# A change to a kernel

A Trainium2 kernel in Tile for eight cores. Each change is traced through the code before it is run; then its result is given, and at the end why.

## The inputs

From the reference program:

~~~python
kernel_name = 'mk_conv_preact_d1_conv_nhwc16_r2_6c1e6b'
_drawn_inputs = setup_float32
def setup_float32(seed: int=0):
    np.random.seed(seed)
    _w = jnp.asarray
    def _rec_inputs():
        import jax
        import jax.numpy as jnp
        _gk = jax.random.key(0)
        x = -0.0002928 + 1 * jax.random.normal(jax.random.fold_in(_gk, 1), (8, 256, 32, 16), jnp.float32)
        return x
    x = _rec_inputs()
    def _L0_conv_setup():
        import jax, jax.numpy as jnp
        import numpy as np
        B, S, C_IN, M = (8, 256, 32, 16)
        C_OUT, N_HEADS = (32, 8)
        C_H = C_OUT * N_HEADS
        def _mv_linear(x, W, b):
            return jnp.einsum('oc,bscm->bsom', W, x) + b[None, None, :, None]
        key = jax.random.key(0)
        ks = jax.random.split(key, 9)
        scale = 0.02
        return {'x': jax.random.normal(ks[0], (B, S, C_IN, M), dtype=jnp.float32), 'Wq': jax.random.normal(ks[1], (C_H, C_IN), dtype=jnp.float32) * scale, 'bq': jnp.zeros((C_H,), dtype=jnp.float32), 'Wk': jax.random.normal(ks[2], (C_H, C_IN), dtype=jnp.float32) * scale, 'bk': jnp.zeros((C_H,), dtype=jnp.float32), 'Wv': jax.random.normal(ks[3], (C_H, C_IN), dtype=jnp.float32) * scale, 'bv': jnp.zeros((C_H,), dtype=jnp.float32), 'Wo': jax.random.normal(ks[4], (C_OUT, C_H), dtype=jnp.float32) * scale, 'bo': jnp.zeros((C_OUT,), dtype=jnp.float32)}
    _L0_conv_all = _L0_conv_setup()
    _L0_conv_in = {k: v for k, v in _L0_conv_all.items() if k in ('Wq', 'bq', 'Wk', 'bk', 'Wv', 'bv', 'Wo', 'bo')}
    del _L0_conv_all
    return {'x': x, 'L0_conv_Wq': _L0_conv_in['Wq'], 'L0_conv_bq': _L0_conv_in['bq'], 'L0_conv_Wk': _L0_conv_in['Wk'], 'L0_conv_bk': _L0_conv_in['bk'], 'L0_conv_Wv': _L0_conv_in['Wv'], 'L0_conv_bv': _L0_conv_in['bv'], 'L0_conv_Wo': _L0_conv_in['Wo'], 'L0_conv_bo': _L0_conv_in['bo']}
def setup_float32(seed=0):
    import zlib
    import numpy as np
    out = dict(_drawn_inputs(seed))
    spreads = {'L0_conv_bq': (0.0, 0.388),
     'L0_conv_bk': (0.0, 0.338),
     'L0_conv_bv': (0.0, 0.1),
     'L0_conv_bo': (0.0, 0.1)}
    factors = {'L0_conv_Wq': 8.0, 'L0_conv_Wk': 3.111}
    for name, (base, spread) in spreads.items():
        noise = np.random.default_rng([zlib.crc32(name.encode()), seed]).standard_normal(out[name].shape)
        drawn = base * np.exp(spread * noise) if base else spread * noise
        out[name] = jnp.asarray(drawn.astype(out[name].dtype))
    for name, factor in factors.items():
        out[name] = (out[name] * factor).astype(out[name].dtype)
    return out
def setup_inputs():
    return {k: jnp.asarray(v).astype(jnp.bfloat16) for k, v in setup_float32(0).items()}
~~~

## The kernel

This version passes the check below.

~~~python
from contextlib import ExitStack
import concourse.bass as bass
import concourse.tile as tile
from concourse import mybir
from concourse.libnrt import PhysicalAddress
from concourse.masks import make_identity
from concourse.replica_groups import get_dma_mask_from_physical, logical_to_physical_core_id
BF = mybir.dt.bfloat16
F32 = mybir.dt.float32
I32 = mybir.dt.int32
ALU = mybir.AluOpType
ACT = mybir.ActivationFunctionType
AX = mybir.AxisListType
ENG = mybir.EngineType
EPS = 1e-5
ORDER = """
sum0 sq0 dupk sum1 sq1 dupq st0s st1s msq0 sq2 wqt cen0 v0 wkt sq3 sum23 gra0 av0 wqT1 msq1 cen1 wkT
v1 stat23 sq6 gmm0 av1 wqT0 va23 gra1 tmm0 vb23.D sq7 vc23.D gmm1 wot tev0.A vd23.P sum47 tmm1 pow23
sq4 qk0a sq5 wotc.D qk0b max0a tev1.A qk1 n2.P max0b stat47 exp0a qk2 n3.D va47 exp0b max1 vb47.P
gram2 qk3 vc47.P gm2 vd47.P exp1 max2 pow47 tm2 xt0 max3 te2.A xe0.D n6.P exp2 qk4 n4.D r0.D qk5
n5.D n7.P max4 exp3 gram4 qk6 gm4 max5 cs0 exp4 gram6 r1.P tm4 max6 qk7 exp5 gm6 dupv te4.D cs1 xt2
exp6 csc0 max7 qk8 wos0.P tm6 xe2.D r2.P exp7 max8 wf0 qk9 wb0 qk10 te6.A open r3.D max9 cs2 exp8
fin0 cs3 max10 xt4 exp9 csc1 qk11 y0 wos1.P xe4.D qk12 max11 send0 exp10 wf1 r4.D wb1 cs4 max12
exp11 fin1 qk13 y1 rcvx0 qk14 wos2.D exp12 ilx0.P r5.D max13 wf2 cs5 qk15 wos3.D exp13 wb2 max14
fin2 rcvy0 wf3 stx0 xt6 send1 wb3 ily0.A y2 send2 rcvx1 r6.D max15 rcvy1 cs6 ilx1.P exp14 fin3 sty0
ily1.D wos4.D sty1 exp15 y3 wf4 ra7 xe6.D rcvx2 csa7 stx1 send3 wb4 il2.A fin4 rb7 wos5.D y4 csb7
wf5 rcvx3 wos6.D send4 wb5 st2 wf6 il3.D fin5 wb6 y5 send5 st3 fin6 il4.A y6 send6 ila5.D ilb5.A st4
ila6.D ilb6.A sta6 stb6
"""
def input_shard_spec():
    return {"x": (None, None, None, ("core_a", "core_b", "hbm"))}
class CopyOnAct:
    def __init__(self, nc):
        self.tensor_copy = nc.scalar.copy
def kernel(tc, ins, outs):
    nc = tc.nc
    x, out = ins["x"], outs[0]
    Wq, Wk, Wv, Wo = (ins["L0_conv_W" + k] for k in "qkvo")
    bq, bk, bv, bo = (ins["L0_conv_b" + k] for k in "qkvo")
    NB = 8
    groups = [(0, 2, (0, 1)), (2, 4, (0, 1)), (4, 5, (0, 1)), (5, 6, (0, 1)), (6, 7, (0, 1)), (7, 8, (0,)), (7, 8, (1,))]
    lo_of, hi_of, ms_of = zip(*groups)
    group_of = {(b, m): gi for gi, (lo, hi, ms) in enumerate(groups) for b in range(lo, hi) for m in ms}
    width = [(hi - lo) * len(ms) for lo, hi, ms in groups]
    with (
        tc.sbuf_pool(name="const", bufs=1) as cp,
        tc.sbuf_pool(name="work", bufs=2) as wp,
        tc.psum_pool(name="pqk", bufs=4) as pqk,
        tc.psum_pool(name="pg", bufs=1) as ppg,
        tc.psum_pool(name="pt", bufs=1) as ppt,
        tc.psum_pool(name="pc", bufs=2) as ppc,
        tc.manual_schedule(engines={ENG.PE, ENG.Activation, ENG.DVE, ENG.Pool, ENG.SP}),
        ExitStack() as stack,
    ):
        x_sb = cp.tile([128, NB, 2, 64], BF, name="x_sb")
        xv = x.rearrange("b (p s) c m -> p b (s c m)", p=128)
        x_dst = x_sb[:].rearrange("p b s f -> p b (s f)")
        wq_in = cp.tile([128, 2, 32], BF, name="wq_in")
        wk_in = cp.tile([128, 2, 32], BF, name="wk_in")
        wv_in = cp.tile([128, 2, 32], BF, name="wv_in")
        wo_in = cp.tile([32, 256], BF, name="wo_in")
        bv_in = cp.tile([128, 2], BF, name="bv_in")
        bo_own = cp.tile([66, 2, 32], BF, name="bo_own")
        warm = cp.tile([1, 2], F32, name="warm")
        wview = lambda w: w.rearrange("(h p) c -> p h c", h=2)
        rows = lambda v, n: v[None, :].to_broadcast([n, 256])
        nc.vector.memset(warm[:], 0.0)
        wkT = cp.tile([66, 256], BF, name="wkT")
        wqT = cp.tile([66, 2, 256], BF, name="wqT")
        blank = cp.tile([128, 512 * max(width)], BF, name="blank")
        nc.vector.memset(wqT[64:66], 0.0)
        nc.vector.memset(bo_own[:], 0.0)
        nc.scalar.activation(out=warm[:, 1:2], in_=warm[:, 0:1], func=ACT.Exp)
        nc.sync.dma_start(out=x_dst[:, 0:2], in_=xv[:, 0:2])
        nc.sync.dma_start(out=wk_in[:], in_=wview(Wk))
        nc.sync.dma_start(out=wq_in[:], in_=wview(Wq))
        nc.sync.dma_start(out=x_dst[:, 2:4], in_=xv[:, 2:4])
        nc.sync.dma_start(out=wkT[64:66], in_=rows(bk, 2))
        nc.sync.dma_start(out=x_dst[:, 4:8], in_=xv[:, 4:8])
        for m in range(2):
            nc.sync.dma_start(out=wqT[64 + m : 65 + m, m], in_=rows(bq, 1))
        nc.sync.dma_start(out=wv_in[:], in_=wview(Wv))
        nc.sync.dma_start(out=wo_in[:], in_=Wo[:, :])
        nc.sync.dma_start(out=bv_in[:], in_=bv.rearrange("(h p) -> p h", h=2))
        for m in range(2):
            nc.sync.dma_start(out=bo_own[64 + m : 65 + m, m], in_=bo[None, :])
        par = cp.tile([66, 66], I32, name="par")
        nc.gpsimd.iota(par[:], pattern=[[1, 66]], base=0, channel_multiplier=1)
        ident = cp.tile([128, 128], BF, name="ident")
        make_identity(nc, ident[:])
        nc.gpsimd.memset(blank[:].bitcast(F32), 0.0)
        avg = cp.tile([128, 128], F32, name="avg")
        nc.vector.memset(avg[:], 1.0 / 16384.0)
        xc = cp.tile([128, NB, 2, 66], BF, name="xc")
        nc.vector.memset(xc[:, :, :, 64:66], 1.0)
        par2 = cp.tile([66, 66], I32, name="par2")
        nc.vector.tensor_scalar(par2[:], par[:], 1, None, op0=ALU.bitwise_and)
        mask = cp.tile([66, 66], F32, name="mask")
        nc.vector.tensor_scalar(mask[:], par2[:], -1.0, 1.0, op0=ALU.mult, op1=ALU.add)
        mone = cp.tile([128, 4], F32, name="mone")
        nc.vector.memset(mone[:], -1.0)
        mhalf = cp.tile([128, NB], F32, name="mhalf")
        nc.vector.memset(mhalf[:], -0.5)
        avs = [cp.tile([66, 1], F32, name=f"av{b}") for b in range(2)]
        for t in avs:
            nc.vector.memset(t[64:66], 1.0)
        y_all = [cp.tile([128, 8, 64 * w], BF, name=f"y_all{gi}") for gi, w in enumerate(width)]
        for t, w in zip(y_all, width):
            nc.sync.dma_start(out=t[:].rearrange("p r f -> p (r f)"), in_=blank[:, 0 : 512 * w])
        junk = cp.tile([128, NB, 128], BF, name="junk")
        st = cp.tile([128, 2, NB], F32, name="st")
        rstd = cp.tile([128, NB], F32, name="rstd")
        v0s = [cp.tile([128, 1], F32, name=f"v0_{b}") for b in range(2)]
        def squares(b):
            nc.scalar.activation(
                out=junk[:, b], in_=x_sb[:, b].rearrange("p s f -> p (s f)"), func=ACT.Square,
                accum_out=st[:, 1, b : b + 1],
            )
        def row_sums(lo, hi):
            nc.vector.tensor_reduce(
                out=st[:, 0, lo:hi], in_=x_sb[:, lo:hi].rearrange("p b s f -> p b (s f)"), axis=AX.X, op=ALU.add
            )
        def stats_pe(lo, hi):
            ps = ppc.tile([128, 2, hi - lo], F32, name="pc")
            nc.tensor.matmul(ps[:], avg[:], st[:, :, lo:hi], start=True, stop=True)
            return ps
        def dup(w_in, w2):
            for h in range(2):
                nc.gpsimd.tensor_copy(
                    out=w2[:, h, 0:64].rearrange("p (c m) -> p c m", m=2),
                    in_=w_in[:, h].unsqueeze(2).to_broadcast([128, 32, 2]),
                )
        def dup_v():
            for m in range(2):
                nc.gpsimd.tensor_copy(out=wv2[:, :, m, m:64:2], in_=wv_in[:])
                nc.gpsimd.tensor_copy(out=wv2[:, :, m, 64 + m], in_=bv_in[:])
        wk2 = cp.tile([128, 2, 64], BF, name="wk2")
        wq2 = cp.tile([128, 2, 64], BF, name="wq2")
        def weight_T(w2):
            ps = pqk.tile([64, 256], BF, name="qk")
            for h in range(2):
                nc.tensor.transpose(ps[:, h * 128 : (h + 1) * 128], w2[:, h, :], ident[:])
            return ps[:]
        wv2 = cp.tile([128, 2, 2, 66], BF, name="wv2")
        nc.gpsimd.memset(wv2[:], 0.0)
        woT = cp.tile([128, 2, 32], BF, name="woT")
        t_sbs, xcTs, pgs, gms, pts, ptxs, stash = {}, {}, {}, {}, {}, {}, {}
        def centre(b, M):
            nc.vector.tensor_scalar(xc[:, b, :, 0:64], x_sb[:, b], M, None, op0=ALU.subtract)
        def normalize(b, eng):
            eng.tensor_scalar(
                xc[:, b, :, 0:64], x_sb[:, b], ms[:, 0, b : b + 1], rstd[:, b : b + 1],
                op0=ALU.subtract, op1=ALU.mult,
            )
        def gram1(pg, i, b):
            for s in range(2):
                a = xc[:, b, s, :]
                nc.tensor.matmul(pg[:, i], a, a, start=(s == 0), stop=(s == 1))
        def gram(b0):
            pg = ppg.tile([66, 2, 66], F32, name="pg")
            for i in range(2):
                gram1(pg, i, b0 + i)
            pgs[b0] = pg
        def gm_stage(b0):
            gm = wp.tile([66, 2, 66], BF, name="gm")
            nc.vector.tensor_tensor(
                out=gm[:], in0=pgs[b0][:], in1=mask[:].unsqueeze(1).to_broadcast([66, 2, 66]), op=ALU.mult
            )
            gms[b0] = gm
        def tm_stage(b0):
            pts[b0] = ppt.tile([66, 2, 256], F32, name="pt")
            for i in range(2):
                nc.tensor.matmul(pts[b0][:, i], gms[b0][:, i], wkT[:], start=True, stop=True)
        def t_evac(b0, eng):
            pt = pts[b0]
            t_sb = wp.tile([66, 2, 256], BF, name="t_sb", bufs=3)
            eng.tensor_copy(out=t_sb[:], in_=pt[:])
            for i in range(2):
                t_sbs[b0 + i] = t_sb[:, i]
        def xcT_pe(b0):
            ptx = ppg.tile([66, 2, 2, 128], BF, name="pg")
            for i in range(2):
                for s in range(2):
                    nc.tensor.transpose(ptx[:, i, s], xc[:, b0 + i, s, :], ident[:])
            ptxs[b0] = ptx
        def xcT_evac(b0, eng):
            xcT = wp.tile([66, 2, 2, 128], BF, name="xcT", bufs=4)
            if b0 == 0:
                for i in range(2):
                    if eng is nc.vector:
                        eng.tensor_scalar(xcT[:, i], ptxs[0][:, i], avs[i][:], None, op0=ALU.mult)
                    else:
                        nc.scalar.activation(out=xcT[:, i], in_=ptxs[0][:, i], func=ACT.Copy, scale=avs[i][:])
            else:
                eng.tensor_copy(out=xcT[:], in_=ptxs[b0][:])
            for i in range(2):
                xcTs[b0 + i] = xcT[:, i]
        def wo_transpose():
            stash["wot"] = ps = ppc.tile([128, 2, 32], BF, name="pc")
            wo_v = wo_in[:].rearrange("o (h p) -> o h p", h=2)
            for h in range(2):
                nc.tensor.transpose(ps[:, h], wo_v[:, h], ident[0:32, 0:32])
        ms = cp.tile([128, 2, NB], F32, name="ms")
        sq = cp.tile([128, NB], F32, name="sq")
        vv = cp.tile([128, NB], F32, name="vv")
        def var_a(ps, lo, hi):
            nc.vector.tensor_copy(out=ms[:, :, lo:hi], in_=ps[:])
        def var_b(lo, hi, eng):
            eng.tensor_tensor(out=sq[:, lo:hi], in0=ms[:, 0, lo:hi], in1=ms[:, 0, lo:hi], op=ALU.mult)
        def var_c(lo, hi, eng):
            eng.tensor_tensor(out=vv[:, lo:hi], in0=ms[:, 1, lo:hi], in1=sq[:, lo:hi], op=ALU.subtract)
        def var_d(lo, hi, eng):
            eng.tensor_scalar(vv[:, lo:hi], vv[:, lo:hi], 0.0, EPS, op0=ALU.max, op1=ALU.add)
        def rstd_of(lo, hi):
            nc.gpsimd.tensor_tensor(out=rstd[:, lo:hi], in0=vv[:, lo:hi], in1=mhalf[:, lo:hi], op=ALU.pow)
        qks, nms, es, rss = {}, {}, {}, {}
        def qk_stage(u):
            b, m = divmod(u, 2)
            qk = pqk.tile([128, 2, 256], F32, name="qk")
            dst = [qk[:, h] for h in range(2)]
            qks[u] = [(qk, 2), dst]
            for h in range(2):
                nc.tensor.matmul(
                    dst[h], wqT[:, m, h * 128 : (h + 1) * 128], t_sbs[b], start=True, stop=True
                )
        def max_half(u, i):
            qk, w = qks[u][i]
            nm = wp.tile([128, w], F32, name=f"nm{w}", bufs=4)
            nc.vector.tensor_reduce(out=nm[:], in_=qk[:], axis=AX.X, op=ALU.max, negate=True)
            nms.setdefault(u, []).extend(nm[:, i : i + 1] for i in range(w))
        def max_stage(u):
            max_half(u, 0)
        def exp_half(u, h):
            b, m = divmod(u, 2)
            j = 2 * m + h
            if j == 0:
                es[b] = wp.tile([128, 4, 256], BF, name="e", bufs=3)
                rss[b] = wp.tile([128, 4], F32, name="rs", bufs=3)
            nc.scalar.activation(
                out=es[b][:, j], in_=qks[u][-1][h], func=ACT.Exp, bias=nms[u][h],
                accum_out=rss[b][:, j : j + 1],
            )
        def exp_stage(u):
            for h in range(2):
                exp_half(u, h)
        pcs, woss, wbs, rs, cs_sbs = {}, {}, {}, {}, {}
        def r_stage(b, ms=(0, 1), eng=nc.vector):
            n = 2 * len(ms)
            rt = wp.tile([128, n], BF, name=f"r{n}")
            with nc.allow_low_precision("softmax weights feed a bf16 matmul"):
                if eng is nc.vector:
                    eng.reciprocal(out=rt[:], in_=rss[b][:, 2 * ms[0] : 2 * ms[0] + n])
                else:
                    eng.tensor_tensor(out=rt[:], in0=rss[b][:], in1=mone[:], op=ALU.pow)
            for m in ms:
                rs[b, m] = rt[:, 2 * (m - ms[0]) : 2 * (m - ms[0]) + 2]
        def colsum_stage(b, ms=(0, 1)):
            gi = group_of[b, ms[0]]
            if gi not in pcs:
                if ms == (1,):
                    pcs[gi] = pqk.tile([128, 512], F32, name="qk")
                else:
                    pcs[gi] = ppc.tile([128, 512], F32, name="pc")
            cs = pcs[gi][:, 0 : 2 * width[gi]].rearrange("p (b m k) -> p b m k", m=len(ms), k=2)
            for i, m in enumerate(ms):
                for k in range(2):
                    for h in range(2):
                        nc.tensor.matmul(
                            cs[:, b - lo_of[gi], i, k : k + 1], es[b][:, 2 * m + h, k * 128 : (k + 1) * 128],
                            rs[b, m][:, h : h + 1], start=(h == 0), stop=(h == 1),
                        )
        def cs_copy(gi):
            cs_sbs[gi] = wp.tile([128, 2 * width[gi]], F32, name="cs_sb")
            nc.vector.tensor_copy(out=cs_sbs[gi][:], in_=pcs[gi][:, 0 : 2 * width[gi]])
        def wos_stage(gi):
            w = width[gi]
            wos = wp.tile([128, w, 2, 32], BF, name=f"wos{w}")
            eng, cs = nc.vector, pcs[gi][:, 0 : 2 * w]
            if gi in cs_sbs:
                eng, cs = nc.gpsimd, cs_sbs[gi][:]
            eng.tensor_tensor(
                out=wos[:],
                in0=woT[:].unsqueeze(1).to_broadcast([128, w, 2, 32]),
                in1=cs.rearrange("p (a k) -> p a k", k=2).unsqueeze(3).to_broadcast([128, w, 2, 32]),
                op=ALU.mult,
            )
            woss[gi] = wos
        def wf_of(gi):
            return pcs[gi][0:66, 16 : 16 + 32 * width[gi]]
        def wf_stage(gi):
            lo, hi, ms = groups[gi]
            wf = wf_of(gi).rearrange("p (b m o) -> p b m o", b=hi - lo, m=len(ms))
            wos = woss[gi][:].rearrange("p (b m) k o -> p b m k o", m=len(ms))
            for i, m in enumerate(ms):
                for k in range(2):
                    nc.tensor.matmul(wf[:, :, i], wv2[:, k, m, :], wos[:, :, i, k], start=(k == 0), stop=(k == 1))
        def wb_stage(gi):
            lo, hi, ms = groups[gi]
            n, k = hi - lo, len(ms)
            wb = wp.tile([66, n, 32, k], BF, name=f"wb{n * k}")
            wf = wf_of(gi).rearrange("p (b m o) -> p b m o", b=n, m=k)
            wbv = wb[:].rearrange("p b o m -> p b m o")
            bias = bo_own[:, ms[0] : ms[0] + k]
            nc.vector.tensor_tensor(
                out=wbv, in0=wf, in1=bias.unsqueeze(1).to_broadcast([66, n, k, 32]), op=ALU.add
            )
            wbs[gi] = wb
        def fin_of(gi):
            n = hi_of[gi] - lo_of[gi]
            return pcs[gi][:, 144 : 144 + 64 * width[gi]].rearrange("p (b s f) -> p b s f", b=n, s=2)
        def fin_stage(gi):
            fin, wb = fin_of(gi), wbs[gi]
            for i in range(hi_of[gi] - lo_of[gi]):
                for s in range(2):
                    nc.tensor.matmul(
                        fin[:, i, s], xcTs[lo_of[gi] + i][:, s], wb[:, i].rearrange("p o m -> p (o m)"),
                        start=True, stop=True,
                    )
        def y_stage(gi):
            lo, hi, ms = groups[gi]
            n = hi - lo
            xs = x_sb[:, lo:hi]
            if len(ms) == 1:
                xs = xs.rearrange("p b s (c m) -> p b s c m", m=2)[:, :, :, :, ms[0]]
            nc.vector.tensor_tensor(
                out=y_all[gi][:, 0].rearrange("p (b s f) -> p b s f", b=n, s=2), in0=fin_of(gi), in1=xs, op=ALU.add
            )
        def open_exchange():
            nonlocal cc
            cc = stack.enter_context(
                tc.collective(
                    replica_groups=[list(range(8))], shared_outs=[t[:] for t in y_all], sems=len(groups) + n_pairs + 1,
                )
            )
        n_pairs = sum(w == 4 for w in width)
        def pieces(gi):
            if width[gi] < 4:
                return [(gi, 0, 64 * width[gi])]
            return [(gi, 0, 128), (len(groups) + gi, 128, 256)]
        def receive(arm, dst, sem, acquire):
            others = [
                logical_to_physical_core_id(arm.logical + k, arm.node_id_4, trn_type="TRN2") for k in range(1, 8)
            ]
            inc = sum(get_dma_mask_from_physical(p, dst).bit_count() for p in others)
            cc.wait_inc(sem, inc, acquire=[acquire])
        def receive_piece(gi, i):
            for arm in tc.SwitchCoreId([ENG.Pool], n=512):
                if arm.logical % 8 == 0:
                    dst = logical_to_physical_core_id(arm.logical, arm.node_id_4, trn_type="TRN2")
                    sem, f0, f1 = pieces(gi)[i]
                    receive(arm, dst, cc.sems[sem], y_all[gi][:, :, f0:f1])
        def send(gi):
            for arm in tc.SwitchCoreId([ENG.Pool], n=512):
                r = arm.logical % 8
                dst = logical_to_physical_core_id(arm.logical - r, arm.node_id_4, trn_type="TRN2")
                if r == 0:
                    if gi == 0:
                        cc.wait_entry_barrier(synchronizes=[t[:] for t in y_all])
                    if gi >= len(groups) - 3:
                        receive(arm, dst, cc.sems[gi], y_all[gi][:])
                else:
                    to = PhysicalAddress.from_phys(dst)
                    mask_to_dst = get_dma_mask_from_physical(arm.pa.phys, dst)
                    for sem, f0, f1 in pieces(gi):
                        cc.remote_dma(
                            y_all[gi][:, r, f0:f1], y_all[gi][:, 0, f0:f1], remote_sem=cc.sems[sem], pid=to.pnc,
                            routing_id=to.rid, dma_engine_mask=mask_to_dst, local_sem=cc.sems[-1],
                        )
                    if gi == len(groups) - 1:
                        cc.wait_inc(
                            cc.sems[-1], (len(groups) + n_pairs) * mask_to_dst.bit_count(),
                            acquire_for_writing=[t[:] for t in y_all], block_collective=True,
                        )
        cc = None
        yos = {}
        parts = {"": (0, 2), "x": (0, 2), "y": (2, 4), "a": (0, 1), "b": (1, 2)}
        def interleave(gi, eng, part):
            lo, hi, ms = groups[gi]
            q0, q1 = parts[part]
            n = 2 * (hi - lo)
            if ms != (1,):
                yos[gi, part] = cp.tile([128, q1 - q0, 32, 8, 2], BF, name=f"yo{gi}{part}")
            yo = yos[group_of[lo, 0], part]
            if len(ms) == 1:
                src = y_all[gi][:].rearrange("p r (q c) -> p q c r", q=n)
                dst = yo[:, :, :, :, ms[0]]
            else:
                src = y_all[gi][:].bitcast(F32).rearrange("p r (q c) -> p q c r", q=n)
                dst = yo[:].rearrange("p q c r m -> p q (c r m)").bitcast(F32).rearrange(
                    "p q (c r) -> p q c r", r=8
                )
            def copy():
                for q in range(q0, q1):
                    eng.tensor_copy(out=dst[:, q - q0], in_=src[:, q])
            if gi >= 2 and eng is not nc.gpsimd:
                copy()
                return
            engine = {id(nc.gpsimd): ENG.Pool, id(nc.vector): ENG.DVE}.get(id(eng), ENG.Activation)
            for arm in tc.SwitchCoreId([engine], n=512):
                if arm.logical % 8 == 0:
                    copy()
        def store(gi, part):
            yo = yos[group_of[lo_of[gi], 0], part]
            q0, q1 = parts[part]
            b = lo_of[gi] + q0 // 2
            for arm in tc.SwitchCoreId([ENG.SP], n=512):
                if arm.logical % 8 == 0:
                    if q1 - q0 == 2:
                        nc.sync.dma_start(
                            out=out[b].rearrange("(p s) c m -> p (s c m)", p=128),
                            in_=yo[:].rearrange("p s c r m -> p (s c r m)"),
                        )
                    else:
                        nc.sync.dma_start(
                            out=out[b].rearrange("(p s) c m -> s p (c m)", s=2)[q0],
                            in_=yo[:].rearrange("p s c r m -> p (s c r m)"),
                        )
        def msq_stage(b):
            stash["msq", b] = msq = cp.tile([128, 1], F32, name=f"msq{b}")
            mean = stash["st", b][:, 0, 0:1]
            nc.vector.tensor_scalar(msq[:], mean, mean, EPS, op0=ALU.mult, op1=ALU.subtract)
        def v_stage(b):
            nc.vector.tensor_scalar(
                v0s[b][:], stash["st", b][:, 1, 0:1], stash["msq", b][:], EPS, op0=ALU.subtract, op1=ALU.max
            )
        def av_stage(b):
            nc.gpsimd.tensor_tensor(
                out=avs[b][0:64], in0=v0s[b][0:64], in1=mhalf[0:64, 0:1], op=ALU.pow
            )
        def gram_first(b):
            stash["pg", b] = pg = ppg.tile([66, 1, 66], F32, name="pg")
            gram1(pg, 0, b)
        def gm_first(b):
            stash["gm", b] = gm = cp.tile([66, 66], BF, name=f"gm0_{b}")
            nc.vector.scalar_tensor_tensor(
                out=gm[:], in0=stash["pg", b][:, 0], scalar=avs[b][:], in1=mask[:], op0=ALU.mult, op1=ALU.mult
            )
        def tm_first(b):
            stash["pt", b] = pt = (ppc if b else ppt).tile([66, 256], F32, name="pc" if b else "pt")
            nc.tensor.matmul(pt[:], stash["gm", b][:], wkT[:], start=True, stop=True)
        def t_first(b, e):
            t0 = cp.tile([66, 256], BF, name=f"t0_{b}")
            if e == "A":
                nc.scalar.activation(out=t0[:], in_=stash["pt", b][:], func=ACT.Copy, scale=avs[b][:])
            else:
                nc.vector.tensor_scalar(t0[:], stash["pt", b][:], avs[b][:], None, op0=ALU.mult)
            t_sbs[b] = t0[:]
        def wq_evac(m):
            nc.scalar.activation(out=wqT[0:64, m], in_=stash["wqt"], func=ACT.Copy, scale=mask[0:64, m : m + 1])
        def qk_half(h):
            half = pqk.tile([128, 1, 256], F32, name="qk")
            qks.setdefault(0, [[]])[-1].append(half[:, 0])
            qks[0].insert(-1, (half, 1))
            nc.tensor.matmul(
                half[:, 0], wqT[:, 0, h * 128 : (h + 1) * 128], t_sbs[0], start=True, stop=True
            )
        copiers = {"A": CopyOnAct(nc), "P": nc.gpsimd, "D": nc.vector}
        on_engine = {}
        todo = dict(
            sum23=lambda: row_sums(2, 4), sum47=lambda: row_sums(4, 8), pow23=lambda: rstd_of(2, 4),
            dupk=lambda: dup(wk_in, wk2), dupq=lambda: dup(wq_in, wq2),
            wkt=lambda: stash.update(wkt=weight_T(wk2)), wqt=lambda: stash.update(wqt=weight_T(wq2)),
            wkT=lambda: nc.scalar.copy(out=wkT[0:64], in_=stash["wkt"]),
            qk0a=lambda: qk_half(0), qk0b=lambda: qk_half(1),
            exp0a=lambda: exp_half(0, 0), exp0b=lambda: exp_half(0, 1),
        )
        for b in range(2):
            todo[f"sum{b}"] = lambda b=b: row_sums(b, b + 1)
            todo[f"st{b}s"] = lambda b=b: stash.update({("st", b): stats_pe(b, b + 1)})
        for lo, hi in ((2, 4), (4, 8)):
            q = f"{lo}{hi - 1}"
            todo["stat" + q] = lambda lo=lo, hi=hi: stash.update({("ms", lo): stats_pe(lo, hi)})
            todo["va" + q] = lambda lo=lo, hi=hi: var_a(stash["ms", lo], lo, hi)
            for name, f in zip("bcd", (var_b, var_c, var_d)):
                on_engine[f"v{name}{q}"] = lambda e, f=f, lo=lo, hi=hi: f(lo, hi, copiers[e])
        for m, letter in enumerate("ab"):
            todo[f"r{letter}7"] = lambda m=m: r_stage(7, (m,))
            todo[f"cs{letter}7"] = lambda m=m: colsum_stage(7, (m,))
        todo["max0a"] = lambda: max_half(0, 0)
        todo["max0b"] = lambda: max_half(0, 1)
        todo["dupv"] = dup_v
        todo["wot"] = wo_transpose
        on_engine["wotc"] = lambda e: copiers[e].tensor_copy(out=woT[:], in_=stash["wot"][:])
        todo["open"] = open_exchange
        todo["pow47"] = lambda: rstd_of(4, 8)
        by_number = dict(
            max=max_stage, exp=exp_stage, qk=qk_stage, gram=gram, gm=gm_stage, tm=tm_stage, xt=xcT_pe,
            cs=colsum_stage, csc=cs_copy, wf=wf_stage, wb=wb_stage, fin=fin_stage,
            y=y_stage, send=send, rcvx=lambda gi: receive_piece(gi, 0), rcvy=lambda gi: receive_piece(gi, 1), sq=squares, msq=msq_stage, v=v_stage, av=av_stage, gra=gram_first,
            gmm=gm_first, tmm=tm_first, wqT=wq_evac, cen=lambda b: centre(b, stash["st", b][:, 0, 0:1]),
        )
        on_engine.update(
            tev=t_first,
            te=lambda b, e: t_evac(b, copiers[e]),
            r=lambda b, e: r_stage(b, eng=copiers[e]),
            wos=lambda gi, e: wos_stage(gi),
            n=lambda b, e: normalize(b, nc.gpsimd if e == "P" else nc.vector),
            xe=lambda b, e: xcT_evac(b, CopyOnAct(nc) if e == "A" else nc.vector),
        )
        for part in parts:
            on_engine["il" + part] = lambda gi, e, part=part: interleave(gi, copiers[e], part)
            by_number["st" + part] = lambda gi, part=part: store(gi, part)
        for word in ORDER.split():
            name, _, e = word.partition(".")
            stage = name.rstrip("0123456789")
            if name in todo:
                todo[name]()
            elif name in on_engine:
                on_engine[name](e)
            elif e:
                on_engine[stage](int(name[len(stage) :]), e)
            else:
                by_number[stage](int(name[len(stage) :]))
~~~

## The check

Each version is built for the chip and then run in the instruction-level simulator with its race detector on. The run must end, and the outputs must be finite and agree with the reference within bounds. A version can fail by a data race, a semaphore race, a deadlock, NaN or inf, wrong values, a read of memory that it has not written, or a refusal by the build. The simulator fills memory that was never written with NaN and refuses most reads of bytes that still belong to an earlier tile. Tile gives a tile its slot at its first write; tiles of one tag take their slots in the order in which the code first writes them, while other ready work may be reordered; a deadlock over slots is found when the kernel is built.

## Change 1, to the kernel above

~~~diff
--- before.py
+++ after.py
@@ -14,18 +14,18 @@
 ENG = mybir.EngineType
 EPS = 1e-5
 ORDER = """
-sum0 sq0 dupk sum1 sq1 dupq st0s st1s msq0 sq2 wqt cen0 v0 wkt sq3 sum23 gra0 av0 wqT1 msq1 cen1 wkT
-v1 stat23 sq6 gmm0 av1 wqT0 va23 gra1 tmm0 vb23.D sq7 vc23.D gmm1 wot tev0.A vd23.P sum47 tmm1 pow23
-sq4 qk0a sq5 wotc.D qk0b max0a tev1.A qk1 n2.P max0b stat47 exp0a qk2 n3.D va47 exp0b max1 vb47.P
-gram2 qk3 vc47.P gm2 vd47.P exp1 max2 pow47 tm2 xt0 max3 te2.A xe0.D n6.P exp2 qk4 n4.D r0.D qk5
-n5.D n7.P max4 exp3 gram4 qk6 gm4 max5 cs0 exp4 gram6 r1.P tm4 max6 qk7 exp5 gm6 dupv te4.D cs1 xt2
-exp6 csc0 max7 qk8 wos0.P tm6 xe2.D r2.P exp7 max8 wf0 qk9 wb0 qk10 te6.A open r3.D max9 cs2 exp8
-fin0 cs3 max10 xt4 exp9 csc1 qk11 y0 wos1.P xe4.D qk12 max11 send0 exp10 wf1 r4.D wb1 cs4 max12
-exp11 fin1 qk13 y1 rcvx0 qk14 wos2.D exp12 ilx0.P r5.D max13 wf2 cs5 qk15 wos3.D exp13 wb2 max14
-fin2 rcvy0 wf3 stx0 xt6 send1 wb3 ily0.A y2 send2 rcvx1 r6.D max15 rcvy1 cs6 ilx1.P exp14 fin3 sty0
-ily1.D wos4.D sty1 exp15 y3 wf4 ra7 xe6.D rcvx2 csa7 stx1 send3 wb4 il2.A fin4 rb7 wos5.D y4 csb7
-wf5 rcvx3 wos6.D send4 wb5 st2 wf6 il3.D fin5 wb6 y5 send5 st3 fin6 il4.A y6 send6 ila5.D ilb5.A st4
-ila6.D ilb6.A sta6 stb6
+sq0 sum0 dupk sum1 sq1 dupq st0s st1s msq0 sq2 wkt cen0 v0 wqt sq3 sum23 gra0 av0 wkT msq1 wqT1 cen1
+v1 stat23 wqT0 gmm0 av1 va23 sq7 gra1 tmm0 vb23.D sq6 vc23.D gmm1 wot tev0.A vd23.P sum47 tmm1 pow23
+sq4 qk0a sq5 wotc.D qk0b max0a tev1.A qk1 n3.P max0b stat47 exp0a qk2 n2.D va47 exp0b max1 vb47.P
+gram2 qk3 vc47.P gm2 vd47.P exp1 max2 pow47 tm2 xt0 max3 te2.A n5.P exp2 n4.D qk4 xe0.D qk5 r0.D
+dupv max4 exp3 gram4 qk6 n7.P gm4 max5 cs0 exp4 tm4 n6.P max6 qk7 exp5 r1.D te4.D cs1 gram6 csc0
+exp6 max7 qk8 wos0.P qk9 gm6 open r2.D exp7 max8 wf0 cs2 xt2 wb0 max9 exp8 fin0 qk10 r3.D y0 send0
+tm6 exp9 xe2.D cs3 max10 qk11 xt4 te6.A csc1 r4.D max11 wos1.P cs4 exp10 qk12 csc2 rcvx0 xe4.D wf1
+ilx0.P max12 qk13 exp11 qk14 wb1 max13 fin1 exp12 qk15 rcvy0 y1 stx0 wos2.P r5.D ily0.P max14 exp13
+cs5 wf2 xt6 wos3.D wb2 max15 exp14 fin2 wf3 send1 sty0 wb3 rcvx1 y2 fin3 r6.D exp15 ilx1.D cs6 rcvy1
+send2 ra7 y3 stx1 send3 ily1.D xe6.A csa7 wos4.D sty1 wos5.D rb7 wf4 wf5 csb7 il2.A wb4 wos6.D fin4
+wb5 fin5 y4 send4 rcvx2 il3.A wf6 st2 y5 send5 wb6 fin6 st3 y6 send6 rcvx3 il4.D ila5.A ilb5.D st4
+ila6.A ilb6.D sta6 stb6
 """
 def input_shard_spec():
     return {"x": (None, None, None, ("core_a", "core_b", "hbm"))}
~~~

### Trace

1. The diff has one hunk, the `ORDER` string; no function body, shape or semaphore changes. What it alters:
   - Setup (lines 1-2): `wkt` now precedes `wqt`; the `sq*`, `sum0`, `wqT*` words move. Touches tag `qk`, tiles `st`, `wkT`, `wqT`.
   - Lines 3-5: `n2`..`n7` swap engines and places; `xe0`, `gram4`, `gram6`, `tm4`, `dupv` move. Touches `xc`, tags `pg`, `pt`, `t_sb`.
   - Lines 6-9: `r*` on DVE, a new `csc2` with `wos2.P`, `cs*`, `xt2`, `xt4`, `xe*` moved. Touches tags `pc`, `cs_sb`, `e`, `rs`, `r4`.
   - Lines 7-12: places of `send*`, `rcvx*`, `rcvy*`, `il*`, `st*`; `il3` goes to Activation, `il4` to DVE. Touches `y_all`, `cc.sems`, `yos`.

2. Tag `qk`, four slots. First writes run wkt, wqt, qk0a, qk0b, qk1, qk2, qk3, qk4 and so on. Does any writer come before the last reader of its predecessor? qk1 needs `wkT` (line 1, earlier). qk2 needs `wqT1` and `wqT0` (both earlier). qk3 needs `exp0a`, qk4 needs `exp0b`, both in line 3. In the middle, qk10 needs `exp6`, which opens line 6. Last, qk15 needs `exp11` and the tile of `csb7` needs `exp12`; both are in line 8 and earlier. The rotation has no cycle.

3. Tag `pg`, one slot, alternates gram and transpose tiles: gra0→gmm0→gra1→gmm1→gram2→gm2→xt0→xe0→gram4→gm4→gram6→gm6→xt2→xe2→xt4→xe4→xt6. The new string has each reader before the next writer: `xe0.D` in line 4 before `gram4` in line 5, and `gm6` before `xt2` in line 6. Tag `pt`: tmm0→tev0→tm2→te2→tm4→te4→tm6→te6, also in order.

4. Tag `pc`, two slots: st0s, st1s, stat23, wot, tmm1, stat47, pcs0, pcs1, pcs2, pcs3, pcs4, pcs5. stat23 needs cen0/v0/msq0 and wot needs v1: both earlier. stat47 needs `wotc.D`: earlier in line 3. pcs2 first written by `cs4` in line 7 needs `y0` (line 6). pcs3 by `cs5` needs `y1` (line 8). pcs4 by `cs6` needs `y2`, which stands before it in line 9. pcs5 by `csa7` needs `y3`, before it in line 10. No slot deadlock follows.

5. SBUF rings. `e` has three slots: exp6 needs cs0, exp8 needs cs1, exp10 needs cs2, exp12 needs cs3, exp14 needs cs4; each precedes. `nm2` with four: max15 needs exp11, earlier. `r4` with two: r2 needs cs0, r6 needs cs4, both earlier. `cs_sb` with two: `csc2` is a third tile and needs `wos0.P` of line 6. The new `csc2` puts `wos2.P` on Pool reading `cs_sbs[2]` in SBUF; the Trainium skill, in its PSUM page, bars GpSimd from PSUM, and the copy keeps that legal.

6. Does any moved read now lack its writer? gram2 follows `n3.P` and `n2.D`, which follow `pow23`. gram4 follows `n5.P`, `n4.D`; gram6 follows `n7.P`, `n6.P`. stat47 follows sq4..sq7 and sum47. r3 follows exp6 and exp7; ra7 follows exp14; rb7 follows exp15. wf0 follows `dupv` and wos0. fin2 follows `xe4.D`, fin4 follows `xe6.A`. All compute inputs are there.

7. The exchange. Which line orders core 0's reads of received rows? For groups 0 and 1, `pieces` gives two parts, received by `rcvx` and `rcvy`. Words run rcvx0, ilx0; rcvy0, ily0; rcvx1, ilx1; rcvy1, ily1. Those pairs are in order.

8. Groups 2 and 3 have width 2, so `pieces` is one entry, `(2, 0, 128)` or `(3, 0, 128)`. `send` receives for itself only under `if gi >= len(groups) - 3`, which with seven groups is gi ≥ 4. So for 2 and 3 the only wait is `cc.wait_inc(sem, inc, acquire=[acquire])` from `rcvx2` and `rcvx3`.

9. Where do these stand? Line 10 reads `... csb7 il2.A wb4 ...`, and `rcvx2` comes in line 11, after `send4`. Line 11 reads `rcvx2 il3.A wf6 ...`, and `rcvx3` comes after `send6`. Before the change the words were `rcvx2` … `il2.A` and `rcvx3` … `il3.D`. The order is now reversed for both groups.

10. Could something else order il2 behind the arrivals? `interleave(2, ...)` takes `src = y_all[gi][:]` with all eight r rows and, since gi ≥ 2 and the engine is not Pool, calls `copy()` directly on Activation. The last local writer of `y_all[2]` before it is `y2` on DVE, into row 0; rows 1..7 locally hold only the zeros of the `blank` DMA. The rows r = 1..7 are written on core 0 by other cores' `cc.remote_dma(y_all[gi][:, r, f0:f1], ...)`. Core 0's `send(2)` arm has no wait, since gi is 2 and not 0. The entry barrier in `send0` orders only the start of the exchange. Semaphore `cc.sems[2]` is waited on only later, by Pool. Dependency tracking goes by program order, so the read hangs on `y2` and not on a later acquire; the acquire can at best be made to follow the read.

11. So core 0's Activation reads of `y_all[2]` rows 1..7 have no order with the remote writes to those bytes. The same holds for `il3.A` and `y_all[3]`. If the reads win, the rows are zeros and `st2` stores seven of eight cores' channels wrongly; if they lose, the values may be right, but nothing guarantees it. The other groups: `il4.D` follows `send4`, `ila5`/`ilb5` follow `send5`, and `il*6` follow `send6`, each with its receive inside.

12. Forecast. Pool rings and PSUM banks close on every step, so a build deadlock is not expected. The certain fault is the missing order between remote DMA writes into `y_all[2]` and `y_all[3]` and the interleave reads. It is an unordered pair on every schedule, so the race detector should meet it before the outputs are compared; wrong values are the second possibility.

Verdict before the run: it fails with a data race (chance of passing: 4 in 100).

### Result

The version failed with a data race.

~~~text
concourse.bass_interp.WorkerRaceCondition: Worker process crashed during simulation: 1 (exit code 1)
Worker 1 raised bass_rust.RaceCondition: Multi-core race on y_all2_168: prior op issued by core 3, current op issued by core 0 (detected on core 0)
READ(y_all2_168) without proper synchronization with prior op WRITE(y_all2_168) that updates collective_2_88 to 16, but this READ only waited on collective_2_88 >= 0.
Prior Instruction I-3248 :  PL RemoteDMAHostgenTriggerAnt wait:S[monotonic_255]>=R[Pool_monotonic_255_cnt] out=[dt.bfloat16@y_all2_168_set+384:[[1024, 128], [1, 128]]] in=[dt.bfloat16@y_all2_168_set:[[1024, 128], [1, 128]]] local_sem_update=SyncUpdate(sync_type='semaphore', id=110, ant_name='collective_9_88', update_mode='sem-add-imm', update_value=16, update_reg=None) dma_engine_masks=[65535] alu_ops=[0] n_srcs=[1] n_dsts=[1] dst_core_ids=[4] dst_routing_ids=[0] dst_write_sems=[103] dst_write_sem_names=['collective_2_88'] src_core_ids=[256] src_read_sems=[256] src_read_sem_names=['']  layer=t [cut]
Current Instruction I-4427 : ACT TensorCopy wait:S[DVE_88]>=72 out=[dt.float32@yo2_4426_set:[[512, 128], [1, 256]]] in=[dt.float32@y_all2_168_set:[[512, 128], [1, 32], [64, 8]]]  layer=timed_kernel
Prior Instruction Traceback:
File "kernel.py", line 513, in kernel
by_number[stage](int(name[len(stage) :]))
File "kernel.py", line 365, in send
cc.remote_dma(
Current Instruction Traceback:
File "kernel.py", line 511, in kernel
on_engine[stage](int(name[len(stage) :]), e)
File "kernel.py", line 501, in <lambda>
on_engine["il
~~~

## Trying a fix

Steps 9 to 11 found this. `il2.A` is the ACT read of `y_all2`, core 3's RemoteDMA at offset 384 fills row 3, and `collective_2_88` waited on only at 0 is the late `rcvx2`. `rcvx3` after `il3.A` is the same slip. Each receive must precede its interleave.

~~~diff
--- before.py
+++ after.py
@@ -24,6 +24,6 @@
 ilx0.P max12 qk13 exp11 qk14 wb1 max13 fin1 exp12 qk15 rcvy0 y1 stx0 wos2.P r5.D ily0.P max14 exp13
 cs5 wf2 xt6 wos3.D wb2 max15 exp14 fin2 wf3 send1 sty0 wb3 rcvx1 y2 fin3 r6.D exp15 ilx1.D cs6 rcvy1
-send2 ra7 y3 stx1 send3 ily1.D xe6.A csa7 wos4.D sty1 wos5.D rb7 wf4 wf5 csb7 il2.A wb4 wos6.D fin4
-wb5 fin5 y4 send4 rcvx2 il3.A wf6 st2 y5 send5 wb6 fin6 st3 y6 send6 rcvx3 il4.D ila5.A ilb5.D st4
+send2 ra7 y3 stx1 send3 ily1.D xe6.A csa7 wos4.D sty1 wos5.D rb7 wf4 wf5 csb7 rcvx2 il2.A wb4 wos6.D fin4
+wb5 fin5 y4 send4 rcvx3 il3.A wf6 st2 y5 send5 wb6 fin6 st3 y6 send6 il4.D ila5.A ilb5.D st4
 ila6.A ilb6.D sta6 stb6
 """
~~~

With `rcvx2` before `il2.A` and `rcvx3` before `il3.A`, each read waits for all announced arrivals of its group. No count or tile changes. Activation on core 0 now waits for the peers' `send2` and `send3`, which need nothing from those reads, so no cycle forms. Every other receive already precedes its interleave. The remaining risk is a fault in the reordered words that the first stop hid; the rings recount cleanly. Chance of passing: 88 in 100.

The patched version passed the check.

The pass confirms that the announcements placed after the reads were the fault. Moving `rcvx2` before `il2.A` and `rcvx3` before `il3.A` cures it: on core 0 Activation now waits for the arrivals. That is the order the data needs, and it gives up only the unprotected overlap; the rest of the change stays. The `rcvx3` move was not tested alone, and the patched version was not run on a chip.

## Why change 1 failed

The rule is the settled meaning of `cc.wait_inc`: by default it executes nothing, and it makes this core's later reads and writes of the acquired bytes wait for the count, not the earlier ones. Before the change `rcvx2` and `rcvx3` stood ahead of `il2.A` and `il3.D`, and that place alone protected the copies.

On a chip the harm is possible: nothing makes Activation wait for the seven remote rows, so `st2` could store the `blank` zeros. Not run on a chip.

The trace in hindsight. Steps 8 to 11 decided it. The message confirms the `y_all[2]` pair. The `y_all[3]` pair was not reached in the failing run, and the patched version has neither.

One false statement is in step 10: "Semaphore `cc.sems[2]` is waited on only later, by Pool". `receive` calls `cc.wait_inc` without `block_collective=True`, so Pool executes no wait there; later reads and writes of the acquired bytes would have waited. The conclusion stands. Step 1 also overstates the engine changes in `n2`..`n7`: only `n2`, `n3` and `n5` change engine, while `n4` stays on DVE and `n6` and `n7` stay on Pool. Nothing in the verdict rests on it.

The recounted `qk`, `pg`, `pt`, `pc`, `e` and `r4` rings in steps 2 to 5 agree with the code, and the patched version, which leaves them as they were, was built and ran to the end, so they hid no slot deadlock.

To carry over. When a schedule string is reordered, check for every access that must come after remote arrivals, and that only a `wait_inc` orders, that the `wait_inc` acquiring those bytes still stands earlier in the code, since it protects only later accesses.
